# A change to a kernel

A Trainium2 kernel in raw Bass. Each change is traced through the code before it is run; then its result is given, and at the end why.

## The inputs

From the reference program:

~~~python
kernel_name = 'mk_decoder_preln_d1_seqx_r4_d495e4'
~~~

The reference program's inputs, by name, type and shape:

~~~text
x: float32 [2, 1024, 256]
ctx_1024: float32 [2, 154, 256]
fside_Bx16xSxS2_0: float32 [2, 16, 1024, 154]
mask_Bx16xSxS2_bk1: bool [2, 16, 1024, 154]
L0_attn_w_qkv: float32 [256, 768]
L0_attn_w_out: float32 [512, 256]
L0_attn_alpha: float32 [16]
L0_attn_beta: float32 [16]
L0_xattn_Wq: float32 [256, 1024]
L0_xattn_bq: float32 [1024]
L0_xattn_Wk: float32 [256, 1024]
L0_xattn_bk: float32 [1024]
L0_xattn_Wv: float32 [256, 1024]
L0_xattn_bv: float32 [1024]
L0_xattn_Wo: float32 [1024, 256]
L0_xattn_bo: float32 [256]
L0_ffn_gate_w: float32 [8, 256]
L0_ffn_gate_b: float32 [8]
L0_ffn_w1: float32 [8, 256, 352]
L0_ffn_b1: float32 [8, 352]
L0_ffn_w3: float32 [8, 256, 352]
L0_ffn_b3: float32 [8, 352]
L0_ffn_w2: float32 [8, 352, 256]
L0_ffn_b2: float32 [8, 256]
L0_ffn_sw1: float32 [256, 352]
L0_ffn_sb1: float32 [352]
L0_ffn_sw3: float32 [256, 352]
L0_ffn_sb3: float32 [352]
L0_ffn_sw2: float32 [352, 256]
L0_ffn_sb2: float32 [256]
~~~

## The kernel

This version passes the check below. Parts that the changes do not touch are left out, as marked.

~~~python
from collections import namedtuple
from contextlib import ExitStack
import numpy as np
import concourse.bass as bass
from concourse import mybir
ALU = mybir.AluOpType
ACT = mybir.ActivationFunctionType
AX = mybir.AxisListType
F32 = mybir.dt.float32
U8 = mybir.dt.uint8
I32 = mybir.dt.int32
U32 = mybir.dt.uint32
P = 128
B = 2
S = 1024
D = 256
N = B * S
# ... lines 18 to 24 left out
NE = 8
F = 352
# ... lines 27 to 29 left out
NS = (2 * N + NE * (P - 1)) // P
XW = D + 2
# ... lines 32 to 35 left out
NR = 8
class Signal:
    def __init__(self, sem, events):
        self.sem = sem
# ... lines 40 to 43 left out
    def next(self, event):
        self.count += 1
        assert self.at[event] == self.count, (event, self.count)
        return self.sem, 1
class Steps:
    def __init__(self, sem):
        self.sem = sem
        self.count = 0
    def next(self):
        self.count += 1
        return self.sem, 1
# ... lines 55 to 58 left out
    def wait_ge(self, sem, n):
        if n > self.past.get(id(sem), 0):
            self.engine.wait_ge(sem, n)
            self.past[id(sem)] = n
Use = namedtuple("Use", "i e empty filled drained")
# ... lines 64 to 113 left out
def decoder(nc, A, xs, out):
    with ExitStack() as ctx:
# ... lines 116 to 119 left out
        def signal(name, events):
            return Signal(sem(name), events)
        pb = ctx.enter_context(nc.psum_tensor("pb", [P, 8, 512], F32))
        full = [sem(f"full{i}") for i in range(8)]
        free = [sem(f"free{i}") for i in range(8)]
        bank = Banks()
        x = sb("x", [P, NT, D])
# ... lines 127 to 140 left out
        wo = sb("wo", [P, 8, D])
        bqk = sb("bqk", [P, 2, 8])
        bq8 = sb("bq8", [P, 8])
        boB = sb("boB", [P, D])
        bvT = sb("bvT", [P, 8])
        mx = sb("mx", [P, 4, 4, H])
        gw = sb("gw", [P, 2, 32])
        gl = sb("gl", [P, P])
        gbB = sb("gbB", [P, NE])
        iot = sb("iot", [P, NE])
        eoff = sb("eoff", [P, NE])
        slot = sb("slot", [P, NS])
        pace = sb("pace", [P, NS])
        need = sb("need", [P, NS], I32)
        tokid = sb("tokid", [P, NT], I32)
        b13 = sb("b13", [P, 2, 3])
        sw1 = sb("sw1", [P, 2, F])
        sw3 = sb("sw3", [P, 2, F])
        sw2 = sb("sw2", [P, 3, D])
        hA0 = sb("hA0", [P, 256])
        hZ = sb("hZ", [P, 3, 256])
        lg = sb("lg", [P, 4, NE])
        ga = sb("ga", [P, 4, NE])
        gm = sb("gm", [P, 4])
        o1 = sb("o1", [P, NT, NE])
        o2 = sb("o2", [P, NT, NE])
        gt = sb("gt", [P, 4, NE])
        cnt = sb("cnt", [P, 5, NE])
        posf = sb("posf", [P, 2, 4])
        pos = sb("pos", [P, NCH, 2, 4], I32)
        wsel = sb("wsel", [P, 2, 4])
        nti = sb("nti", [P, NE], I32)
        ntf = sb("ntf", [P, NE])
        end = sb("end", [P, NE])
        early = sb("early", [P, NE])
        ntf2 = sb("ntf2", [P, NS - NA])
        jump = sb("jump", [P, NE])
        sei = sb("sei", [P, 2, NS], I32)
        prow = sb("prow", [P, NE], I32)
        KV = sb("KV", [P, NE * 960])
        kT = KV[:, 0:2464].rearrange("p (b j n) -> p b j n", b=B, j=8)
        vm = [KV[:, a:a + 1024].rearrange("p (h n) -> p h n", h=H) for a in (2464, 3744)]
        vr = [KV[:, a:a + 256].rearrange("p (g n) -> p g n", g=4) for a in (3488, 4768)]
        eb = KV[:, 0:NE * 960]
        R3 = sb("R3", [P, 6544])
        wqkv = R3[:, 0:1536].rearrange("p (k n) -> p k n", k=2)
        wk = R3[:, 1536:3584].rearrange("p (k n) -> p k n", k=2)
        wv = R3[:, 3584:5632].rearrange("p (k n) -> p k n", k=2)
        fs = R3[:, 0:2 * 2464].rearrange("p (s h k) -> p s h k", s=2, h=H)
        mk = R3[:, 4928:4928 + 2 * 616].bitcast(U8).rearrange("p (s h k) -> p s h k", s=2, h=H)
        sb2B = R3[:, 6160:6416]
# ... lines 192 to 197 stand in the diff
        R2 = sb("R2", [P, 7168])
        ctxT = R2[:, 0:2 * B * SP].rearrange("p (k b n) -> p k b n", k=2, b=B)
        sel = R2[:, 4200:4328].rearrange("p (j n) -> p j n", j=4)
        selT = hZ[:, 0:2, :].rearrange("p m n -> p (m n)").rearrange("p (j n) -> p j n", j=4)
        pT = R2[:, 0:5120].rearrange("p (s t q) -> p s t q", s=2, t=10)
        oT = R2[:, 5120:7168].rearrange("p (j q) -> p j q", j=8)
        xsl = R2[:, 0:NR * XW].rearrange("p (s n) -> p s n", s=NR)
        xsT = R2[:, 2064:2576].rearrange("p (s k q) -> p s k q", s=2, k=2)
        sA = R2[:, 2576:3280].rearrange("p (s n) -> p s n", s=2)
        sZ = R2[:, 3280:3984].rearrange("p (s n) -> p s n", s=2)
        sT = R2[:, 3984:4752].rearrange("p (s m q) -> p s m q", s=2, m=3)
        cmp_ = R2[:, 4752:4752 + (NS - NA) * NE].rearrange("p (s n) -> p s n", s=NS - NA)
        se = R2[:, 4944:4944 + 2 * (NS - NA)].rearrange("p (i s) -> p i s", i=2)
        R1 = sb("R1", [P, 12288])
        qb = R1[:, 0:1024].rearrange("p (k n) -> p k n", k=2)
        kb = R1[:, 1024:2048].rearrange("p (k n) -> p k n", k=2)
        kvb = R1[:, 2048:3072].rearrange("p (k n) -> p k n", k=2)
        runs = [R1[:, a:a + 4096].rearrange("p (w j n) -> p w j n", w=2, j=4) for a in (3072, 8192)]
        tmps = [R1[:, 7168:8192], R2[:, 1024:2048]]
        den = R3[:, 5632:5632 + P]
        qT = R1[:, 0:2048].rearrange("p (j n) -> p j n", j=8)
        qTs = [oT] + [qT] * (NU - 1)
        att = [R1[:, a:a + 2464].rearrange("p (h k) -> p h k", h=H) for a in (4576, 2048, 7040)]
        wts = [KV[:, 5024:7584], R1[:, 9504:12064]]
        cmpA = R1[:, 12064:12064 + NA * NE].rearrange("p (s n) -> p s n", s=NA)
        seA = R1[:, 12192:12192 + 2 * NA].rearrange("p (i s) -> p i s", i=2)
        ew13 = R1[:, 0:NE * 1408]
        sY = R1[:, 11264:12288].rearrange("p (s n) -> p s n", s=4)
        in_id = sem("in_id")
        in_ctx = sem("in_ctx")
        in_bqk = sem("in_bqk")
        in_cst = sem("in_cst")
        in_bv = sem("in_bv")
        in_x = [sem(f"in_x{c}") for c in range(NCH)]
        in_wk = [sem(f"in_wk{n}") for n in range(2)]
        in_wqkv = sem("in_wqkv")
        in_wv = sem("in_wv")
        in_wout = sem("in_wout")
        in_wq = sem("in_wq")
        in_wo = sem("in_wo")
        in_sm = sem("in_sm")
        in_fs = [sem(f"in_fs{s}") for s in range(2)]
        in_mk = [sem(f"in_mk{s}") for s in range(2)]
        in_ew = sem("in_ew")
        in_ew2 = sem("in_ew2")
        in_row = [sem(f"in_row{i}") for i in range(NR)]
        to_xs = sem("to_xs")
        pad_xs = sem("pad_xs")
        base_out = sem("base_out")
        base_out3 = sem("base_out3")
        to_out = [sem(f"to_out{i}") for i in range(2)]
        zeroed = signal("zeroed", ["ones", "cnt", "pad0", "pad1"])
        stat = signal("stat", [(kc, i, n) for kc in NORMS for i in range(4) for n in range(2)])
        rooted = signal("rooted", [(kc, n) for kc in NORMS for n in range(4)])
        normed = signal("normed", NORMS)
        helped = signal("helped", SPLIT)
        decay = signal("decay", ["add", "recip", "max"])
        decexp = signal("decexp", [0])
        phi = signal("phi", [(c, *p) for c in range(NCH) for p in PHI])
        run = signal("run", [(c, v, j) for c in range(NCH) for blk in range(2) for v in range(2) for j in (blk, blk + 2)])
        carried = signal("carried", [0, 2])
        qks = signal("qks", [(c, f) for c in range(NCH) for f in range(2)])
        qkv = signal("qkv", [(c, f) for c in range(NCH) for f in range(2)])
        dened = signal("dened", range(NCH))
        bq = signal("bq", [0])
        masked = signal("masked", [(t, hs) for t in range(NT) for hs in heads_of(t)])
        topped = signal("topped", [(t, hs, n) for t in range(NT) for hs in heads_of(t) for n in range(3)])
        raised = signal("raised", range(NT))
        summed = signal("summed", range(NT))
        scaled = signal("scaled", [(t, hf) for t in range(NT) for hf in range(2)])
        xbo = signal("xbo", range(NU))
        xsb = signal("xsb", range(NCH))
        gatexp = signal("gatexp", range(NCH))
        gated = signal("gated", range(NCH))
        placed = signal("placed", range(NCH))
        second = signal("second", range(NCH))
        chain = Steps(sem("chain"))
        prows = signal("prows", [0])
        slots = signal("slots", ["early", "late"])
        hBs = signal("hBs", [(half, m) for half in range(2) for m in range(3)])
        hAs = signal("hAs", [(c, h, m) for c, h in SHARED if c != 2 for m in range(3)])
# ... lines 279 to 285 stand in the diff
            k, c = kc
            return bank[("pj", c, "q", 1) if k == 1 else ("q", 2 * c + 1, 7) if k == 2 else ("sm", c, 1, 2)]
        block = ctx.enter_context(nc.Block())
        @block.tensor
        def _(e):
            w = Waits(e)
            def turned(k, c):
                for h in range(2):
                    u = bank.take(("xnT", k, c, h))
                    w.wait_ge(in_id, 32)
                    w.wait_ge(normed.sem, normed[k, c])
                    if (k, c) in SPLIT:
                        w.wait_ge(helped.sem, helped[k, c])
                    w.wait_ge(free[u.e], u.empty)
                    b2 = NORMS.index((k, c)) % 2
                    for i in range(4):
                        ins = e.transpose(pb[:, u.i, i * P:(i + 1) * P], xn[:, b2, i, h * P:(h + 1) * P], ident[:, :])
                    ins.then_inc(full[u.i], 1)
            def await_xnT(k, c):
                for h in range(2):
                    u = bank["xnT", k, c, h]
                    w.wait_ge(free[u.i], u.drained)
            def keys(lo, hi):
                for j in range(lo, hi):
                    u = bank.take(("key", j))
                    w.wait_ge(in_ctx, 16)
                    w.wait_ge(in_wk[j // 4], 16)
                    w.wait_ge(free[u.e], u.empty)
                    for k in range(2):
                        ins = e.matmul(pb[:, u.i, 0:PW], wk[:, k, j * P:(j + 1) * P], ctxT[:, k, :, 0:SK],
                                       start=(k == 0), stop=(k == 1))
                    ins.then_inc(full[u.i], 1)
            def contents(b):
                w.wait_ge(in_ctx, 16)
                w.wait_ge(in_wv, 16)
                for n in range(2):
                    u = bank.take(("con", b, n))
                    w.wait_ge(free[u.e], u.empty)
                    for k in range(2):
                        ins = e.matmul(pb[:, u.i, :], ctxT[:, k, b, 0:P], wv[:, k, 512 * n:512 * n + 512],
                                       start=(k == 0), stop=(k == 1))
                    ins.then_inc(full[u.i], 1)
                u = bank.take(("con", b, 2))
                w.wait_ge(free[u.e], u.empty)
                for k in range(2):
                    for r in range(4):
                        ins = e.matmul(pb[32 * r:32 * r + 32, u.i, 0:256], ctxT[:, k, b, P:SP],
                                       wv[:, k, :].rearrange("p (g r n) -> p g r n", g=4, r=4)[:, :, r, :],
                                       start=(k == 0), stop=(k == 1))
                ins.then_inc(full[u.i], 1)
            def project(c, name, blk, col):
# ... lines 337 to 372 left out
            def mixed(c, between=None):
                w.wait_ge(in_wout, 16)
                for h in range(2):
# ... lines 376 to 379 left out
                    for t in (2 * h, 2 * h + 1):
                        d = bank["div", c, t]
                        w.wait_ge(free[d.i], d.drained)
                        for j in range(4):
                            ins = e.matmul(pb[:, u.i, t % 2 * D:t % 2 * D + D],
                                           runs[c % 2][:, 1, j, t * P:(t + 1) * P], wout[:, j, :],
# ... lines 386 to 399 left out
            def scores(u8):
                d = bank["key", 7]
                w.wait_ge(free[d.i], d.drained)
                for t in (2 * u8, 2 * u8 + 1):
                    for g, (lo, hi) in enumerate(TRIOS):
                        for j in range(lo, hi):
                            d = bank["q", u8, j]
                            w.wait_ge(free[d.i], d.drained)
# ... lines 408 to 428 left out
            def gate_turned(c):
                u = bank.take(("gateT", c))
                d = bank["gate", c]
                w.wait_ge(free[d.i], d.drained)
# ... lines 433 to 445 left out
            def product(u8, hf):
                b = u8 // 4
                uses = [u for g in range(2) for u in bank.take_pair(("av", u8, hf, g))]
                def turned_in(n):
                    d = bank["pT", u8, hf, n // 2]
                    w.wait_ge(free[d.i], d.drained)
# ... lines 452 to 463 left out
            def values(u8, between, amid=None):
                for n in range(3):
                    d = bank["con", B - 1, n]
                    w.wait_ge(free[d.i], d.drained)
# ... lines 468 to 479 left out
            def combined(u8):
                w.wait_ge(in_wo, 32)
                for q in range(2):
                    u = bank.take(("wo", u8, q))
                    w.wait_ge(free[u.e], u.empty)
                    for j in range(8):
                        d = bank["av", u8, j // 4, j // 2 % 2, 0]
                        w.wait_ge(free[d.i], d.drained)
                        ins = e.matmul(pb[:, u.i, 0:D], oT[:, j, q * P:(q + 1) * P], wo[:, j, :],
                                       start=(j == 0), stop=(j == 7))
                    ins.then_inc(full[u.i], 1)
            def combined_by_halves(u8):
                tiles = [bank.take(("wo", u8, q)) for q in range(2)]
                for hf in range(2):
                    for q, u in enumerate(tiles):
                        w.wait_ge(free[u.e], u.empty)
                        for j in range(4 * hf, 4 * hf + 4):
                            d = bank["av", u8, hf, j // 2 % 2, 0]
                            w.wait_ge(free[d.i], d.drained)
                            ins = e.matmul(pb[:, u.i, 0:D], oT[:, j, q * P:(q + 1) * P], wo[:, j, :],
# ... lines 500 to 524 left out
            def shared_out(c, half, amid=None):
                for i in range(2):
                    u = bank.take(("so", c, half, i))
                    w.wait_ge(free[u.e], u.empty)
                    for m, (lo, mw) in enumerate(MT):
                        w.wait_ge(hZs.sem, hZs[c, half, m])
                        ins = e.matmul(pb[:, u.i, 0:D], hZof[2 * c + half][0:mw, m, i * P:(i + 1) * P],
# ... lines 532 to 589 left out
            place(3)
            w_reg = {}
            def expert(s):
                w.wait_ge(slots.sem, slots["early" if s < NA else "late"])
                w_reg[s] = e.value_load(sei[0:1, 0, s:s + 1], min_val=0, max_val=NE - 1)
            def rows_turned(s):
                u = bank.take(("xsT", s))
                w.wait_ge(in_row[s % NR], 16 * (s // NR + 1))
                w.wait_ge(free[u.e], u.empty)
                for k in range(2):
                    ins = e.transpose(pb[:, u.i, k * P:(k + 1) * P], xsl[:, s % NR, k * P:(k + 1) * P], ident[:, :])
                ins.then_inc(full[u.i], 1)
            def hidden(s):
                d = bank["xsT", s]
                w.wait_ge(free[d.i], d.drained)
                w.wait_ge(in_ew, 304)
                for q in range(2):
                    u = bank.take(("hid", s, q))
                    w.wait_ge(free[u.e], u.empty)
                    for k in range(2):
                        ins = e.matmul(pb[:, u.i, 0:F], xsT[:, s % 2, k, :],
                                       ew13[:, bass.ds(w_reg[s] * 1408 + q * 704 + k * F, F)],
                                       start=(k == 0), stop=(k == 1))
                    ins.then_inc(full[u.i], 1)
            def hidden_turned(s):
                u = bank.take(("hT", s))
                w.wait_ge(hsilu.sem, hsilu[s])
                w.wait_ge(free[u.e], u.empty)
                for m, (lo, mw) in enumerate(MT):
                    ins = e.transpose(pb[0:mw, u.i, m * P:(m + 1) * P], sZ[:, s % 2, lo:lo + mw], ident[:, :])
                ins.then_inc(full[u.i], 1)
            def results(s):
                u = bank.take(("y", s))
                d = bank["hT", s]
                w.wait_ge(free[d.i], d.drained)
                w.wait_ge(in_ew2, 256)
                w.wait_ge(free[u.e], u.empty)
                for m, (lo, mw) in enumerate(MT):
                    ins = e.matmul(pb[:, u.i, 0:D], sT[0:mw, s % 2, m, :],
                                   ew2[0:mw, bass.ds(w_reg[s] * 768 + m * D, D)], start=(m == 0), stop=(m == 2))
                ins.then_inc(full[u.i], 1)
            rows_turned(0)
            shared_out(3, 0)
            for s in range(NS + 2):
                if s + 1 < NS:
                    rows_turned(s + 1)
                if s == 0:
                    expert(0)
                if s < NS:
                    hidden(s)
                if s + 1 < NS:
# ... lines 641 to 649 stand in the diff
            w = Waits(e)
            def turned(k, c):
                r = SLOT[k, c]
                n = NORMS.index((k, c))
                if n >= 3:
                    d = spent(NORMS[n - 3])
                    w.wait_ge(full[d.i], d.filled)
                for h in range(1 if n == 0 else 2):
                    u = bank["xnT", k, c, h]
                    w.wait_ge(full[u.i], u.filled)
                    e.copy(xnT[:, r, h, :], pb[:, u.i, :]).then_inc(free[u.i], 1)
            def normalise(k, c):
                n = NORMS.index((k, c))
                if n >= 2:
                    d = bank[("xnT", *NORMS[n - 2], 1)]
                    w.wait_ge(full[d.i], d.filled)
                    w.wait_ge(to_xs, 128 * sum(kc[0] == 3 for kc in NORMS[:n - 1]))
                w.wait_ge(rooted.sem, rooted[(k, c), 3])
                for i in range(2 if (k, c) in SPLIT else 4):
                    ins = e.activation(xn[:, n % 2, i, 0:D], x[:, 4 * c + i, :], ACT.Identity,
                                       bias=nm[:, n % 2, i:i + 1], scale=rs[:, n % 2, i:i + 1])
                ins.then_inc(*normed.next((k, c)))
            def keys(lo, hi):
                w.wait_ge(in_bqk, 16)
                for j in range(lo, hi):
                    u = bank["key", j]
                    w.wait_ge(full[u.i], u.filled)
                    e.activation(kT[:, :, j, :], pb[:, u.i, 0:PW].rearrange("p (b k) -> p b k", b=B), ACT.Identity,
                                 bias=bqk[:, 1, j:j + 1]).then_inc(free[u.i], 1)
            def contents(b):
                for n in range(2):
                    u = bank["con", b, n]
                    w.wait_ge(full[u.i], u.filled)
                    e.copy(vm[b][:, 8 * n:8 * n + 8, :], pb[:, u.i, :].rearrange("p (h n) -> p h n", h=8)
                           ).then_inc(free[u.i], 1)
                u = bank["con", b, 2]
                w.wait_ge(full[u.i], u.filled)
                e.copy(vr[b], pb[:, u.i, 0:256].rearrange("p (g n) -> p g n", g=4)).then_inc(free[u.i], 1)
            def scan(c, kinds):
                for name, blk in kinds:
                    u = bank["pj", c, name, blk]
                    w.wait_ge(full[u.i], u.filled)
                    if c or name == "q":
                        w.wait_ge(phi.sem, phi[c, name, blk] - 2)
                    tmp = tmps[blk]
                    e.activation(tmp[:, 0:512], pb[:, u.i, :], ACT.Exp)
                    e.activation(tmp[:, 512:1024], pb[:, u.i, :], ACT.Relu).then_inc(free[u.i], 1)
            def queries(u8):
                w.wait_ge(bq.sem, bq[0])
                if u8 == 1:
                    w.wait_ge(qks.sem, qks[3, 1])
# ... lines 701 to 730 left out
            def gate(c):
                d = bank["gateT", c]
                w.wait_ge(free[d.i], d.drained)
                e.activation(lg[:, :, :], lg[:, :, :], ACT.Exp).then_inc(*gatexp.next(c))
            def shared_silu(c, half):
                for m, (lo, mw) in enumerate(MT):
                    u = bank["sm", c, half, m]
                    w.wait_ge(free[u.i], u.drained)
                    z = hZof[2 * c + half][0:mw, m, :]
                    e.activation(z, z, ACT.Silu).then_inc(*hZs.next((c, half, m)))
            def shared_first(c, half):
                n = 2 * c + half
                for m, (lo, mw) in enumerate(MT):
                    u = bank["sm", c, half, m]
                    if n:
                        d = bank["sm", (n - 1) // 2, (n - 1) % 2, m]
                        w.wait_ge(free[d.i], d.drained)
# ... lines 748 to 838 left out
            for s in range(NS + 1):
                if s + 1 < NS:
# ... lines 841 to 843 left out
                if s < NS:
# ... lines 845 to 848 left out
        def _(e):
            w = Waits(e)
            def stats(k, c, lo=0, hi=4):
# ... lines 852 to 854 left out
                else:
                    d = bank[("mix", c, (hi - 1) // 2) if k == 2 else ("wo", 2 * c + (hi - 1) // 2, (hi - 1) % 2)]
                    w.wait_ge(free[d.i], d.drained)
# ... lines 858 to 864 left out
            def normalise(k, c):
# ... lines 866 to 871 left out
                for i in (2, 3):
                    ins = e.tensor_scalar(xn[:, n % 2, i, 0:D], x[:, 4 * c + i, :], rs[:, n % 2, i:i + 1],
                                          nm[:, n % 2, i:i + 1], ALU.mult, ALU.add)
# ... lines 875 to 877 left out
                e.tensor_scalar(dec2[:, :, :], dec2[:, :, :], 1.0, None, ALU.add).then_inc(*decay.next("add"))
                w.wait_ge(decay.sem, decay["add"])
# ... lines 880 to 882 left out
            def keys():
                w.wait_ge(in_bqk, 16)
                e.tensor_scalar(bq8[:, :], bqk[:, 0, :], 0.125, None, ALU.mult).then_inc(*bq.next(0))
            def phi_of(c, name, blk):
                u = bank["pj", c, name, blk]
                w.wait_ge(free[u.i], u.drained)
# ... lines 889 to 891 left out
            def times_value(c, blk):
# ... lines 893 to 895 left out
                e.tensor_tensor(kvb[:, blk, :], pb[:, u.i, :], kb[:, blk, :], ALU.mult).then_inc(free[u.i], 1)
            def running(c, v, blk):
# ... lines 898 to 904 left out
                if v:
                    d = bank["pj", c, "kv", blk]
                    w.wait_ge(free[d.i], d.drained)
                for f in range(2):
                    j = 2 * f + blk
                    e.tensor_tensor_scan(runs[c % 2][:, v, j, :], dec2[:, f, blk:blk + 1].broadcast_to([P, CT]),
                                         (kvb if v else kb)[:, blk, :], carry[:, v, j:j + 1] if c % 2 else 0.0,
                                         ALU.mult, ALU.add).then_inc(*run.next((c, v, j)))
# ... lines 913 to 923 left out
            def products(c, v):
# ... lines 925 to 928 left out
                for f in range(2):
                    r = runs[c % 2][:, v, 2 * f:2 * f + 2, :]
                    e.tensor_tensor(r, r, qb, ALU.mult).then_inc(*(qkv if v else qks).next((c, f)))
            def densum(c):
# ... lines 933 to 939 left out
                w.wait_ge(free[u.i], u.drained)
                e.reciprocal(den, den).then_inc(*dened.next(c))
            def divided(c):
                w.wait_ge(qkv.sem, qkv[c, 1])
                for t in range(4):
# ... lines 945 to 947 left out
                    e.tensor_tensor(r, pb[:, u.i, :].rearrange("p (j n) -> p j n", j=4), r, ALU.mult
# ... lines 949 to 956 left out
            def scores(t, groups=range(3)):
# ... lines 958 to 965 left out
                for g in groups:
# ... lines 967 to 971 left out
                    e.tensor_tensor(
                        att[t % 3][:, 2 * lo:2 * hi, :].rearrange("p (r h) k -> p r h k", r=2),
                        pb[:, u.i:u.i + 2, 0:n * SK].rearrange("p r (h k) -> p r h k", h=n),
                        fs[:, s, 2 * lo:2 * hi, :].rearrange("p (r h) k -> p r h k", r=2), ALU.mult
                    ).then_inc(free[u.i], 1)
            def mask(t, hs):
# ... lines 978 to 980 left out
                w.wait_ge(free[d.i], d.drained)
                e.scalar_tensor_tensor(out=att[t % 3][:, lo:hi, :], in0=mk[:, s, lo:hi, :], scalar=-BIG,
                                       in1=att[t % 3][:, lo:hi, :], op0=ALU.mult, op1=ALU.add
                                       ).then_inc(*masked.next((t, hs)))
            def top(t, hs):
# ... lines 986 to 990 left out
                e.tensor_scalar(mx[:, a4, 1, lo:hi], mx[:, a4, 0, lo:hi], -1.0e38, -BIG, ALU.is_le, ALU.mult
                                ).then_inc(*topped.next((t, hs, 1)))
                w.wait_ge(topped.sem, topped[t, hs, 1])
                e.scalar_tensor_tensor(out=mx[:, a4, 1, lo:hi], in0=mx[:, a4, 1, lo:hi], scalar=BIG,
                                       in1=mx[:, a4, 0, lo:hi], op0=ALU.mult, op1=ALU.subtract
# ... lines 996 to 1012 left out
            def attended(u8, qs=(0, 1)):
                w.wait_ge(xbo.sem, xbo[u8])
                for q in qs:
# ... lines 1016 to 1018 left out
                    e.tensor_tensor(x[:, t, :], pb[:, u.i, 0:D], x[:, t, :], ALU.add).then_inc(free[u.i], 1)
# ... lines 1020 to 1026 left out
            def gate(c, amid=None):
# ... lines 1028 to 1031 left out
                e.tensor_copy(xn[:, NORMS.index((3, c)) % 2, :, D].bitcast(I32), tokid[:, 4 * c:4 * c + 4]).then_inc(*chain.next())
# ... lines 1033 to 1039 left out
                step(e.tensor_tensor, lg[:, :, :], lg[:, :, :], per_token(gm[:, :]), ALU.mult)
# ... lines 1041 to 1043 left out
                for i, ox in enumerate((o1, o2)):
# ... lines 1045 to 1047 left out
                    step(e.tensor_tensor, gt[:, :, :], gt[:, :, :], per_expert(iot[:, :]), ALU.mult)
                    step(e.tensor_reduce, gm[:, :], gt[:, :, :], AX.X, ALU.max)
                    step(e.tensor_tensor, o, per_expert(iot[:, :]), per_token(gm[:, :]), ALU.is_equal)
                    step(e.tensor_tensor, gt[:, :, :], o, lg[:, :, :], ALU.mult)
                    step(e.tensor_reduce, wsel[:, i, :], gt[:, :, :], AX.X, ALU.add)
                    if i == 0:
                        step(e.scalar_tensor_tensor, out=ga[:, :, :], in0=o, scalar=-BIG, in1=ga[:, :, :],
                             op0=ALU.mult, op1=ALU.add)
                        if amid is not None:
                            amid()
                step(e.tensor_copy, xn[:, NORMS.index((3, c)) % 2, :, D + 1], wsel[:, 0, :])
# ... lines 1059 to 1061 left out
            def place(c):
# ... lines 1063 to 1072 left out
                w.wait_ge(free[u.i], u.drained)
                step(e.tensor_tensor, ga[:, :, :], ga[:, :, :], per_expert(eoff[:, :]), ALU.add)
                for i, ox in enumerate((o1, o2)):
                    step(e.tensor_tensor, gt[:, :, :], ga[:, :, :], ox[:, 4 * c:4 * c + 4, :], ALU.mult)
# ... lines 1077 to 1086 left out
            def shared_act(c, half):
# ... lines 1088 to 1090 left out
                for m, (lo, mw) in enumerate(MT):
                    u = bank["sm", c, half, m]
                    w.wait_ge(hAs.sem, hAs[c, half, m])
                    e.scalar_tensor_tensor(out=hZof[n][0:mw, m, :], in0=pb[0:mw, u.i, 256:512],
                                           scalar=b13[0:mw, 1, m:m + 1], in1=hA[m][0:mw, :], op0=ALU.add, op1=ALU.mult
                                           ).then_inc(free[u.i], 1)
            def shared_held(c, half):
                n = 2 * c + half
                await_hZ(n)
                for m, (lo, mw) in enumerate(MT):
                    u = bank["sm", c, half, m]
                    d = bank["sm", (n - 1) // 2, (n - 1) % 2, m]
                    w.wait_ge(free[d.i], d.drained)
# ... lines 1104 to 1107 left out
                    e.scalar_tensor_tensor(out=hZof[n][0:mw, m, :], in0=pb[0:mw, u.i, 256:512],
                                           scalar=b13[0:mw, 1, m:m + 1], in1=hA[m][0:mw, :], op0=ALU.add, op1=ALU.mult
                                           ).then_inc(free[u.i], 1)
            def shared_out(c, half):
                w.wait_ge(xsb.sem, xsb[c])
                for i in range(2):
# ... lines 1114 to 1116 left out
                    e.tensor_tensor(x[:, t, :], pb[:, u.i, 0:D], x[:, t, :], ALU.add).then_inc(free[u.i], 1)
# ... lines 1118 to 1206 left out
            step(e.tensor_tensor_scan, end[:, :], ones[:, 0:NE], ntf[:, :], 0.0, ALU.mult, ALU.add)
            step(e.tensor_scalar, jump[:, :], ntf[:, :], -1.0, float(RG // P), ALU.mult, ALU.add)
            step(e.tensor_tensor, cmpA, by_slot(slot[:, 0:NA], NA), by_end(end[:, :], NA), ALU.is_ge)
            step(e.tensor_reduce, seA[:, 0, :], cmpA, AX.X, ALU.add)
            step(e.tensor_tensor, cmpA, cmpA, by_end(jump[:, :], NA), ALU.mult)
            step(e.tensor_reduce, seA[:, 1, :], cmpA, AX.X, ALU.add)
            step(e.tensor_tensor, seA[:, 1, :], seA[:, 1, :], slot[:, 0:NA], ALU.add)
            step(e.tensor_scalar, seA[:, 1, :], seA[:, 1, :], float(P), None, ALU.mult)
# ... lines 1215 to 1222 left out
            step(e.scalar_tensor_tensor, out=need[:, 1:NA], in0=ntf2[:, 0:NA - 1], scalar=16.0, in1=pace[:, 0:NA - 1],
                 op0=ALU.mult, op1=ALU.add)
# ... lines 1225 to 1229 left out
            gate(3, lambda: shared_act(3, 0))
            shared_act(3, 1)
            place(3)
            step(e.tensor_tensor, ntf[:, :], n_e, eoff[:, :], ALU.add)
            w.wait_ge(chain.sem, chain.count)
            e.tensor_copy(prow[:, :], ntf[:, :]).then_inc(*prows.next(0))
            shared_out(3, 0)
            def late_ends():
                w.wait_ge(prows.sem, prows[0])
                step(e.scalar_tensor_tensor, out=ntf[:, :], in0=early[:, :], scalar=-float(P), in1=n_e,
                     op0=ALU.mult, op1=ALU.add)
                step(e.tensor_scalar, ntf[:, :], ntf[:, :], 127.0, None, ALU.add)
                step(e.tensor_copy, nti[:, :], ntf[:, :])
                step(e.tensor_single_scalar, nti[:, :], nti[:, :], 7, ALU.logical_shift_right)
                step(e.tensor_copy, ntf[:, :], nti[:, :])
                step(e.tensor_tensor_scan, end[:, :], ones[:, 0:NE], ntf[:, :], 0.0, ALU.mult, ALU.add)
            def late_jumps():
                step(e.tensor_scalar, jump[:, :], ntf[:, :], -1.0, float(RG // P), ALU.mult, ALU.add)
                step(e.tensor_tensor, jump[:, :], jump[:, :], early[:, :], ALU.subtract)
                step(e.tensor_tensor, jump[:, 0:NE - 1], jump[:, 0:NE - 1], early[:, 1:NE], ALU.add)
                step(e.tensor_tensor, cmp_, by_slot(slot[:, 0:NS - NA], NS - NA), by_end(end[:, :], NS - NA), ALU.is_ge)
                step(e.tensor_reduce, se[:, 0, :], cmp_, AX.X, ALU.add)
            def late_slots():
                step(e.tensor_tensor, cmp_, cmp_, by_end(jump[:, :], NS - NA), ALU.mult)
                step(e.tensor_reduce, se[:, 1, :], cmp_, AX.X, ALU.add)
                step(e.tensor_tensor, se[:, 1, :], se[:, 1, :], slot[:, 0:NS - NA], ALU.add)
                step(e.tensor_scalar, se[:, 1, :], se[:, 1, :], early[:, 0:1], float(P), ALU.add, ALU.mult)
                step(e.tensor_scalar, se[:, 0, :], se[:, 0, :], float(NE - 1), None, ALU.min)
                m = NS - NA - 1
                step(e.tensor_tensor, ntf2[:, 0:m], se[:, 0, 1:m + 1], se[:, 0, 0:m], ALU.is_gt)
                step(e.scalar_tensor_tensor, out=need[:, NA + 1:NS], in0=ntf2[:, 0:m], scalar=16.0,
                     in1=pace[:, NA:NS - 1], op0=ALU.mult, op1=ALU.add)
                w.wait_ge(chain.sem, chain.count)
                e.tensor_copy(sei[:, :, NA:NS], se).then_inc(*slots.next("late"))
            w.wait_ge(in_ew, 304)
            b_reg = {}
            def hidden(s):
                i2 = s % 2
                w.wait_ge(slots.sem, slots["early" if s < NA else "late"])
                b_reg[s] = e.value_load(sei[0:1, 0, s:s + 1], min_val=0, max_val=NE - 1)
                if s >= 2:
                    d = bank["hT", s - 2]
                    w.wait_ge(full[d.i], d.filled)
                u = bank["hid", s, 0]
                w.wait_ge(full[u.i], u.filled)
                e.tensor_tensor(sA[:, i2, :], pb[:, u.i, 0:F], eb[:, bass.ds(b_reg[s] * 960, F)], ALU.add
                                ).then_inc(free[u.i], 1)
                v = bank["hid", s, 1]
                w.wait_ge(full[v.i], v.filled)
                e.tensor_tensor(sZ[:, i2, :], pb[:, v.i, 0:F], eb[:, bass.ds(b_reg[s] * 960 + F, F)], ALU.add
                                ).then_inc(free[v.i], 1)
                w.wait_ge(free[u.i], u.drained)
                w.wait_ge(free[v.i], v.drained)
                e.tensor_tensor(sZ[:, i2, :], sZ[:, i2, :], sA[:, i2, :], ALU.mult).then_inc(*hmul.next(s))
            def results(s):
                u = bank["y", s]
# ... lines 1286 to 1296 stand in the diff
                if s == 0:
# ... lines 1298 to 1303 stand in the diff
                    late_jumps()
                if s == 4:
                    late_slots()
        @block.gpsimd
        def _(e):
            w = Waits(e)
            def add_bo(u8):
                w.wait_ge(in_wo, 32)
                for h in range(2):
                    d = bank["xnT", 2, u8 // 2, h]
                    w.wait_ge(free[d.i], d.drained)
                for t in (2 * u8, 2 * u8 + 1):
                    ins = e.tensor_tensor(x[:, t, :], x[:, t, :], boB[:, :], ALU.add)
                ins.then_inc(*xbo.next(u8))
            def rooting(k, c):
                n = NORMS.index((k, c))
                if n >= 2:
                    w.wait_ge(normed.sem, normed[NORMS[n - 2]])
                w.wait_ge(in_id, 32)
                w.wait_ge(stat.sem, stat[(k, c), 3, 1])
                mean, var = mv[:, n % 2, :, 0], mv[:, n % 2, :, 1]
                sd_, rs_, nm_ = sd[:, n % 2, :], rs[:, n % 2, :], nm[:, n % 2, :]
                e.tensor_tensor(sd_, var, cst[:, 0:1].broadcast_to([P, 4]), ALU.add).then_inc(*rooted.next(((k, c), 0)))
                e.tensor_tensor(nm_, mean, cst[:, 2:3].broadcast_to([P, 4]), ALU.mult).then_inc(*rooted.next(((k, c), 1)))
                w.wait_ge(rooted.sem, rooted[(k, c), 0])
                e.tensor_tensor(rs_, sd_, cst[:, 1:2].broadcast_to([P, 4]), ALU.pow).then_inc(*rooted.next(((k, c), 2)))
                w.wait_ge(rooted.sem, rooted[(k, c), 2])
                e.tensor_tensor(nm_, nm_, rs_, ALU.mult).then_inc(*rooted.next(((k, c), 3)))
            def scale(t):
                a4 = t % 4
                w.wait_ge(summed.sem, summed[t])
                w.wait_ge(zeroed.sem, zeroed[f"pad{t % 2}"])
                if t >= 2:
                    d = bank["pT", t // 2 - 1, 1, 4]
                    w.wait_ge(full[d.i], d.filled)
                main = wts[t % 2][:, 0:2048].rearrange("p (h k) -> p h k", h=H)
                rest = wts[t % 2][:, 2048:2560].rearrange("p (h k) -> p h k", h=H)
                for hf in range(2):
                    h8 = slice(8 * hf, 8 * hf + 8)
                    inv = mx[:, a4, 3, h8].rearrange("p (h a) -> p h a", a=1)
                    e.tensor_tensor(rest[:, h8, 0:SK - P], att[t % 3][:, h8, P:SK], inv.broadcast_to([P, 8, SK - P]),
                                    ALU.mult)
                    e.tensor_tensor(main[:, h8, :], att[t % 3][:, h8, 0:P], inv.broadcast_to([P, 8, P]), ALU.mult
                                    ).then_inc(*scaled.next((t, hf)))
            def scatter_rows(c, k, i):
                e.indirect_dma_start(
                    out=xs, out_offset=bass.IndirectOffsetOnAxis(ap=pos[:, c, k, i:i + 1].bitcast(U32), axis=0),
                    in_=xn[:, NORMS.index((3, c)) % 2, i, :], in_offset=None).then_inc(to_xs, 16)
            def second_weights(c):
                w.wait_ge(to_xs, 128 * c + 64)
                e.tensor_copy(xn[:, NORMS.index((3, c)) % 2, :, D + 1], wsel[:, 1, :]).then_inc(*second.next(c))
# ... lines 1355 to 1366 left out
                w.wait_ge(in_sm, 224)
                w.wait_ge(normed.sem, normed[3, c])
                if (3, c) in SPLIT:
                    w.wait_ge(helped.sem, helped[3, c])
                for t in range(4 * c, 4 * c + 4):
                    ins = e.tensor_tensor(x[:, t, :], x[:, t, :], sb2B, ALU.add)
                ins.then_inc(*xsb.next(c))
            e.memset(ones[:, :], 1.0).then_inc(*zeroed.next("ones"))
            e.memset(cnt[:, 4, :], 0.0).then_inc(*zeroed.next("cnt"))
            e.memset(wts[0][:, 2048:2560], 0.0).then_inc(*zeroed.next("pad0"))
            for kc in NORMS[0:6]:
                rooting(*kc)
            add_bo(0)
            d = bank["mix", 3, 1]
            w.wait_ge(full[d.i], d.filled)
            e.memset(wts[1][:, 2048:2560], 0.0).then_inc(*zeroed.next("pad1"))
            scale(0)
            for u8 in range(1, NU):
                gating = u8 >= 3 and u8 % 2
                if u8 == 2:
                    rooting(2, 2)
                if u8 == 7:
                    rooting(3, 2)
                scale(2 * u8 - 1)
                if u8 == 1:
                    add_bo(1)
                if 2 < u8 < 7 and u8 in BETWEEN:
                    rooting(*BETWEEN[u8])
                if u8 in (4, 6):
                    scatter(u8 // 2 - 2, u8 + 1)
                elif u8 < 7:
                    add_bo(u8 + 1)
                if gating:
                    add_sb2((u8 - 3) // 2)
                scale(2 * u8)
            scale(15)
            w.wait_ge(placed.sem, placed[2])
            w.wait_ge(to_xs, 128 * 2)
            for i in range(4):
                scatter_rows(2, 0, i)
            rooting(3, 3)
            second_weights(2)
            for i in range(4):
                scatter_rows(2, 1, i)
            add_sb2(3)
            w.wait_ge(placed.sem, placed[3])
            w.wait_ge(to_xs, 128 * 3)
            for i in range(4):
                scatter_rows(3, 0, i)
            second_weights(3)
            w.wait_ge(base_out, 64)
# ... lines 1418 to 1424 stand in the diff
                    w.wait_ge(to_out[(s - 1) % 2], added(s - 1))
                elif s:
                    e.wait_ge(to_out[(s - 1) % 2], v)
                if s == NA:
                    w.wait_ge(base_out3, 16)
                e.indirect_dma_start(
                    out=out, out_offset=bass.IndirectOffsetOnAxis(ap=xsl[:, s % NR, D:D + 1].bitcast(U32), axis=0),
                    in_=sY[:, s % 4, :], in_offset=None, compute_op=ALU.add).then_inc(to_out[s % 2], 16)
                if s < 4:
                    scatter_rows(3, 1, s)
        @block.sync
        def _(e):
            w = Waits(e)
            xv = A["x"].rearrange("b (t p) d -> p (b t) d", p=P)
            def fetch_side(t):
                s = t % 2
                if t >= 2:
                    d = bank["s", t - 2, 2, 0]
                    w.wait_ge(free[d.i], d.drained)
                e.dma_start(fs[:, s, :, :], A["fside"][t]).then_inc(in_fs[s], 16)
            def fetch_mask(t):
                s = t % 2
                if t >= 2:
                    w.wait_ge(masked.sem, masked[t - 2, heads_of(t - 2)[-1]])
                else:
                    for q in range(4):
                        d = bank["div", 3, q]
                        w.wait_ge(full[d.i], d.filled)
                e.dma_start(mk[:, s, :, :], A["mask"][t]).then_inc(in_mk[s], 16)
            for i in (0, 2):
                e.dma_start(x[:, i:i + 2, :], xv[:, i:i + 2, :]).then_inc(in_x[0], 16)
            wkv = A["L0_xattn_Wk"].rearrange("(k p) n -> p k n", p=P)
            e.dma_start(wk[:, :, 0:512], wkv[:, :, 0:512]).then_inc(in_wk[0], 16)
            e.dma_start(wqkv, A["L0_attn_w_qkv"].rearrange("(k p) n -> p k n", p=P)).then_inc(in_wqkv, 16)
            e.dma_start(x[:, 4:8, :], xv[:, 4:8, :]).then_inc(in_x[1], 16)
            e.dma_start(wk[:, :, 512:1024], wkv[:, :, 512:1024]).then_inc(in_wk[1], 16)
            e.dma_start(x[:, 8:12, :], xv[:, 8:12, :]).then_inc(in_x[2], 16)
            e.dma_start(wout[:, :, :], A["L0_attn_w_out"].rearrange("(k p) n -> p k n", p=P)).then_inc(in_wout, 16)
            e.dma_start(wv, A["L0_xattn_Wv"].rearrange("(k p) n -> p k n", p=P)).then_inc(in_wv, 16)
            e.dma_start(x[:, 12:16, :], xv[:, 12:16, :]).then_inc(in_x[3], 16)
            e.dma_start(wq[:, :, :], A["L0_xattn_Wq"].rearrange("(k p) n -> p k n", p=P)).then_inc(in_wq, 16)
            e.dma_start(wo[:, :, :], A["L0_xattn_Wo"].rearrange("(k p) n -> p k n", p=P)).then_inc(in_wo, 16)
            e.dma_start(boB[:, :], rows(A["L0_xattn_bo"], D)).then_inc(in_wo, 16)
            e.dma_start(bvT[:, :], A["bvT"]).then_inc(in_bv, 16)
            e.dma_start(gw[:, :, :], A["gateT"]).then_inc(in_sm, 16)
            e.dma_start(gbB[:, :], rows(A["L0_ffn_gate_b"], NE)).then_inc(in_sm, 16)
            e.dma_start(b13[:, :, :], A["b13"]).then_inc(in_sm, 16)
            e.dma_start(iot[:, :], A["iota"]).then_inc(in_sm, 16)
            e.dma_start(eoff[:, :], A["eoff"]).then_inc(in_sm, 16)
            e.dma_start(slot[:, :], A["slot"]).then_inc(in_sm, 16)
            e.dma_start(pace[:, :], A["pace"]).then_inc(in_sm, 16)
# ... lines 1476 to 1480 left out
            e.dma_start(sb2B, rows(A["L0_ffn_sb2"], D)).then_inc(in_sm, 16)
# ... lines 1482 to 1497 left out
            def fetch_eb(lo, hi):
                e.dma_start(eb[:, lo * 960:hi * 960], A["ebias"][:, lo * 960:hi * 960].broadcast_to(
                    [P, (hi - lo) * 960])).then_inc(in_ew, 16)
            def base(c, to):
                d = bank["so", c, 1, 1]
                w.wait_ge(free[d.i], d.drained)
                e.dma_start(out[c * CT:c * CT + CT, :].rearrange("(t p) d -> p t d", p=P),
                            x[:, 4 * c:4 * c + 4, :]).then_inc(to, 16)
            def read(s):
                if s >= NR:
                    w.wait_ge(to_out[s % 2], added(s - NR))
                v = e.value_load(sei[0:1, 1, s:s + 1], min_val=0, max_val=XROWS - P)
                e.dma_start(xsl[:, s % NR, :], xs[bass.ds(v, P), :]).then_inc(in_row[s % NR], 16)
# ... lines 1511 to 1543 left out
            for s in range(NR):
# ... lines 1545 to 1547 left out
            for ex in range(NE):
                v = e.value_load(prow[0:1, ex:ex + 1], min_val=ex * RG, max_val=ex * RG + N)
                e.dma_start(xs[bass.ds(v, P), :], A["pad"][ex * P:(ex + 1) * P, :]).then_inc(pad_xs, 16)
            base(3, base_out3)
            for s in range(NR, NA):
# ... lines 1553 to 1556 left out
            for s in range(NA, NS):
# ... lines 1558 to 1560 left out
            for s in (NS - 2, NS - 1):
                w.wait_ge(to_out[s % 2], added(s))
def layout(inputs):
# ... lines 1564 to 1567 left out
    o["L0_xattn_Wv"] = np.ascontiguousarray(a["L0_xattn_Wv"].reshape(D, H, 64)[:, ORDER]).reshape(D, 1024)
    o["bvT"] = np.ascontiguousarray(a["L0_xattn_bv"].reshape(H, 64)[CROSSED].reshape(8, P).T)
    o["L0_xattn_Wo"] = np.ascontiguousarray(a["L0_xattn_Wo"].reshape(H, 64, D)[CROSSED]).reshape(1024, D)
    ctx = a["ctx_1024"]
    ct = np.zeros((D, B, SP), ctx.dtype)
    ct[:, :, 0:SK] = ctx.transpose(2, 0, 1)
    o["ctxT"] = ct.reshape(D, B * SP)
# ... lines 1575 to 1585 left out
    b13[0, 0:F], b13[1, 0:F] = a["L0_ffn_sb1"], a["L0_ffn_sb3"]
# ... lines 1587 to 1597 left out
    o["pace"] = np.tile(16 * (np.arange(NS) // 2).astype(np.float32), (P, 1))
    o["slot"] = np.tile(np.arange(NS).astype(np.float32), (P, 1))
# ... lines 1600 to 1602 left out
    pad.view(np.int32)[:, D] = N + np.arange(15 * P, dtype=np.int32)
    o["pad"] = pad
    bias = np.zeros((NE, 960), np.float32)
    bias[:, 0:F], bias[:, F:2 * F], bias[:, 2 * F:] = a["L0_ffn_b1"], a["L0_ffn_b3"], a["L0_ffn_b2"]
# ... lines 1607 to 1609 left out
def kernel(**inputs):
# ... lines 1611 to 1617 left out
    out = nc.dram_tensor("out_0_dram", (ZROWS, D), F32, kind="ExternalOutput").ap()
# ... lines 1619 to 1621 left out
    return r.results[0]["out_0_dram"][0:N].reshape(B, S, D)
~~~

## The check

Each version is built for the chip and then run in the instruction-level simulator with its race detector on. The run must end, and the outputs must be finite and agree with the reference within bounds. A version can fail by a data race, a semaphore race, a deadlock, NaN or inf, wrong values, a read of memory that it has not written, or a refusal by the build. The simulator fills memory that was never written with NaN and refuses most reads of bytes that still belong to an earlier tile.

## Change 1, to the kernel above

~~~diff
--- before.py
+++ after.py
@@ -192,6 +192,7 @@
         tri = R3[:, 6416:6544]
         ew2 = R3[:, 0:NE * 768]
         wout = sb("wout", [P, 4, D])
+        yB = wout[:, 2:4, :]
         hA = [hA0[:, :], wout[:, 0, :], wout[:, 1, :]]
         hZ2 = wq[:, 0, 0:768].rearrange("p (m n) -> p m n", m=3)
         hZof = [hZ, hZ, hZ, hZ, hZ, hZ2, hZ, hZ2]
@@ -279,7 +280,7 @@
         hZs = signal("hZs", [(c, h, m) for c, h in SHARED for m in range(3)])
         hmul = signal("hmul", range(NS))
         hsilu = signal("hsilu", range(NS))
-        yrow = signal("yrow", range(NS))
+        weighed = signal("weighed", range(NS))
         def added(s):
             return 16 * (s // 2 + 1)
         def spent(kc):
@@ -641,9 +642,11 @@
                     expert(s + 1)
                 if s == 0:
                     shared_out(3, 1)
+                if s == NS:
+                    results(s - 2)
                 if 1 <= s <= NS:
                     hidden_turned(s - 1)
-                if s >= 2:
+                if s >= 2 and s != NS:
                     results(s - 2)
         @block.scalar
         def _(e):
@@ -1286,11 +1289,15 @@
                 w.wait_ge(full[u.i], u.filled)
                 if s >= 4:
                     w.wait_ge(to_out[s % 2], added(s - 4))
-                e.tensor_tensor(sY[:, s % 4, :], pb[:, u.i, 0:D], eb[:, bass.ds(b_reg[s] * 960 + 2 * F, D)], ALU.add
-                                ).then_inc(free[u.i], 1)
-                w.wait_ge(free[u.i], u.drained)
-                e.tensor_scalar(sY[:, s % 4, :], sY[:, s % 4, :], xsl[:, s % NR, D + 1:D + 2], None, ALU.mult
-                                ).then_inc(*yrow.next(s))
+                w.wait_ge(weighed.sem, weighed[s])
+                e.scalar_tensor_tensor(out=sY[:, s % 4, :], in0=pb[:, u.i, 0:D], scalar=xsl[:, s % NR, D + 1:D + 2],
+                                       in1=yB[:, s % 2, :], op0=ALU.mult, op1=ALU.add).then_inc(free[u.i], 1)
+            def weighed_bias(s):
+                if s >= 2:
+                    d = bank["y", s - 2]
+                    w.wait_ge(free[d.i], d.drained)
+                e.tensor_scalar(yB[:, s % 2, :], eb[:, bass.ds(b_reg[s] * 960 + 2 * F, D)], xsl[:, s % NR, D + 1:D + 2],
+                                None, ALU.mult).then_inc(*weighed.next(s))
             for s in range(NS + 2):
                 if s < NS:
                     hidden(s)
@@ -1298,6 +1305,8 @@
                     shared_out(3, 1)
                 if s >= 2:
                     results(s - 2)
+                if 1 <= s <= NS:
+                    weighed_bias(s - 1)
                 if s == 2:
                     late_ends()
                 if s == 3:
@@ -1418,7 +1427,8 @@
             for s in range(NS):
                 w.wait_ge(slots.sem, slots["early" if s < NA else "late"])
                 v = e.value_load(need[0:1, s:s + 1], min_val=16, max_val=16 * (NS + 4)) if s not in (0, 1, 2, NA) else None
-                w.wait_ge(yrow.sem, yrow[s])
+                d = bank["y", s]
+                w.wait_ge(free[d.i], d.drained)
                 if s >= 2:
                     w.wait_ge(to_out[s % 2], added(s - 2))
                 if s in (1, 2, NA):
~~~

### Trace

1. The hunks, in order.
 - Hunk 1: `yB = wout[:, 2:4, :]`, two rows of 256 floats that alias rows 2 and 3 of the `[P, 4, D]` weight tile.
 - Hunk 2: the signal `yrow` goes, and `weighed` with NS events takes its place.
 - Hunk 3 (tensor queue): at s == NS, `results(NS-2)` moves ahead of `hidden_turned(NS-1)`. This touches the order of `bank.take`.
 - Hunk 4 (vector): `results` becomes one `scalar_tensor_tensor` from PSUM into `sY`. A new `weighed_bias(s)` writes `yB[:, s % 2, :]`.
 - Hunk 5 (vector loop): `weighed_bias(s - 1)` is called for 1 <= s <= NS, after `results(s - 2)`.
 - Hunk 6 (gpsimd): the wait on `yrow` becomes a wait on `free[d.i]` at `d.drained` of bank `("y", s)`.

2. Sizes. NS = (2·2048 + 8·127) // 128 = 5112 // 128 = 39, so s runs 0..40 in the tensor and vector loops. `yB` adds no allocation. `sY` still has 4 slots, `xsl` has NR = 8, and `yB` has 2.

3. Is `yB` free when first written? The printed users of `wout` are its load, the `mixed` matmuls (`wout[:, j, :]`, j 0..3), and `hA`, which uses rows 0 and 1 only. Rows 2 and 3 are therefore last read by the matmuls of `mixed(3)`. The vector queue's `stats` for k == 2 waits on `bank[("mix", c, (hi - 1) // 2)]` drained, so it follows those reads for c = 3. The first `yB` write comes in expert iteration 1, after `full` of `hid(1, ...)`, which the tensor queue raises long after `mixed(3)`. The load is older still, because `mixed` waits `in_wout`. This closes.

4. Who writes `yB` before each read? Vector trips run as follows.
 - s = 0: `hidden(0)` and `shared_out(3, 1)`.
 - s = 1: `hidden(1)`, then `weighed_bias(0)` into slot 0, `weighed` = 1.
 - s = 2: `hidden(2)`; `results(0)` waits `weighed[0]` = 1 and reads slot 0; `weighed_bias(1)` fills slot 1, `weighed` = 2; then `late_ends`.
 - s = 3: `results(1)` needs 2. `weighed_bias(2)` then refills slot 0 after waiting for bank `("y", 0)` drained.
 - s = 20: `results(18)` needs 19, reached in trip 19. `weighed_bias(19)` waits on `y(17)`, drained earlier in trip 20.
 - s = 39: `results(37)`, needing 38 from trip 38; `weighed_bias(38)` waits `y(36)`, issued in trip 38.
 - s = 40: `results(38)` needs 39, reached in trip 39.
 `Signal.next` is called in the order 0..38, which fits its assertion. The Trainium skill's VectorE page warns that the pipeline flush does not make a same-engine read-after-write safe; the wait `w.wait_ge(weighed.sem, weighed[s])` supplies the order. Overwriting is held by the `free[d.i]` wait, because the instruction that reads slot s % 2 raises that very semaphore.

5. Does `weighed_bias` read `xsl` before its row lands? There is no direct wait on `in_row` on the vector queue. `rows_turned(s)` on the tensor queue waits `in_row[s % NR]`, the turned rows feed `hidden(s)`, and the vector queue waits `full` of `hid(s, 0)` in trip s. `weighed_bias(s)` runs in trip s + 1. The order is carried through semaphores, so the read is covered.

6. Can `xsl` slot s be refilled too early? `read(s + 8)` waits `to_out[s % 2]` at `added(s)`. That count needs the scatter of s, which needs `y(s)` drained, which follows both vector reads of the slot in program order and, for the bias, through the `weighed` wait. This closes.

7. Is `eb` loaded, and is the register valid? `w.wait_ge(in_ew, 304)` precedes the loop. `b_reg[s]` is loaded in trip s and last used in trip s + 1, one trip sooner than before. The offset e·960 + 704 with width 256 ends exactly at the record's 960.

8. Are the operands legal? `scalar_tensor_tensor` takes `in0` from PSUM, `in1` and a `[P, 1]` scalar from SBUF, all fp32 and all starting at partition 0. That is one tensor input from PSUM, the limit the skill's PSUM page gives for VectorE, and one SBUF tensor input. `tensor_scalar` has one SBUF tensor and a pointer scalar, both in quadrant 0, so no quadrant mismatch arises. The write goes to SBUF.

9. Is the arithmetic unchanged? The old form was (y + b2)·w. The new form is `in0`·scalar + `in1` = y·w + (b2·w), with `ALU.mult` first and `ALU.add` second. Column D + 1 is the weight in both; column D is the integer index. Only rounding differs.

10. Does the scatter see a finished `sY`? Formerly `free` came from the add and `yrow` from the later multiply. Now the single instruction that writes `sY` raises `free[u.i]` on completion, so a gpsimd wait at `d.drained` covers the data. Could another increment satisfy that count? Every printed refill of a bank waits `free[u.e]` at `u.empty` before it fills, and consumers raise `free` only after `full`. The inside of `Banks` is left out, but the number of increments per y use is one before and after, so `drained` keeps its meaning. A bank reused later raises the count further, which a greater-or-equal wait tolerates, and the reuse itself follows the drain.

11. Is `sY` slot reuse held? `results(s)` waits `to_out[s % 2]` at `added(s - 4)` for s >= 4, unchanged. Slot 3 overlaps `cmpA` and `seA` at 12064 and 12192, as it did, and the early slot chain ends with waits on `chain` before the rows can be fetched. The extra `weighed` wait only delays the write.

12. Does the tensor reorder close a cycle? At s = 39 the queue issues `results(37)`, then `hidden_turned(38)`; at s = 40, `results(38)`. `results(37)` needs `hT(37)` drained by ScalarE, and `hidden_turned(37)` was issued in trip 38. `hT(37)` needs `hsilu[37]`, which comes from `hmul[37]` in vector trip 37. None of this printed chain asks for `hT(38)`. The vector queue has `weighed[37]` from trip 38, so `y(37)` can drain. `hidden_turned(38)` then needs `hmul[38]` from vector trip 38, which lies ahead of `results(37)` on the vector queue. The scalar lines that copy `hT` into `sT` are left out; the slot they fill for 38 is 38 % 2 = 0, last read by `results(36)`, already issued in trip 38, while `results(37)` reads slot 1.

13. Can the swapped `take` meet a bank still held? The last takes are `hid(38, 0)`, `hid(38, 1)`, `hT(37)`, `y(36)`, `y(37)`, `hT(38)`, `y(38)`. If the eight banks are given in turn, `y(37)` takes the bank of `hid(37, 0)` and `hT(38)` that of `hid(37, 1)`, both drained in vector trip 37. The allocator is unseen, but consumers look uses up by key, so they follow the new order. No printed consumer of the earlier uses waits for the later ones.

14. Do leftovers of `yrow` remain? The one wait on it is replaced and the one producer removed. No other printed line names it.

15. Weighing: no fault is found. The riskiest new access is the overwrite and read of `yB`, two rows over a former weight tile. It is closed by `w.wait_ge(weighed.sem, weighed[s])` for reads, by the wait on `("y", s - 2)` drained for reuse, and by the drained `mix` banks for the first write. The remaining doubt lies in the unseen allocator and scalar loop around the last-trip swap. The forecast is that the version passes.

Verdict before the run: it passes the check (chance of passing: 90 in 100).

### Result

The version passed the check. It also gave the right result on a Trainium2 chip.

## Why change 1 passed

A near version failed with a data race:

~~~text
RaceCondition: Single-core race (core 0)
READ(wout) without proper synchronization with prior op WRITE(wout) which is DVE instruction #616, but this READ is only synchronized with DVE instructions through #614.
Prior Instruction I-7559 : DVE TensorScalarPtr out=[dt.float32@wout_set+512:[[1024, 128], [1, 256]]] in=[dt.float32@KV_set:R[DVE_tmp_7564][[7680, 128], [1, 256]], dt.float32@R2_set+773:[[7168, 128], [1, 1]]] op0=AluOpType.mult reverse0=False op1=AluOpType.bypass reverse1=False apply_transpose=False is_tensor_scalar_addr=False is_scalar_tensor_tensor=False is_tensor_tensor_scan=False negate_second_output=False  update:S[weighed]++1
[cut]
~~~

From that version to this one:

~~~diff
--- before.py
+++ after.py
@@ -282,5 +282,4 @@
         hsilu = signal("hsilu", range(NS))
         weighed = signal("weighed", range(NS))
-        yrow = signal("yrow", range(NS))
         def added(s):
             return 16 * (s // 2 + 1)
@@ -1286,6 +1285,4 @@
                 w.wait_ge(free[v.i], v.drained)
                 e.tensor_tensor(sZ[:, i2, :], sZ[:, i2, :], sA[:, i2, :], ALU.mult).then_inc(*hmul.next(s))
-                e.tensor_scalar(yB[:, i2, :], eb[:, bass.ds(b_reg[s] * 960 + 2 * F, D)], xsl[:, s % NR, D + 1:D + 2],
-                                None, ALU.mult).then_inc(*weighed.next(s))
             def results(s):
                 u = bank["y", s]
@@ -1295,5 +1292,11 @@
                 w.wait_ge(weighed.sem, weighed[s])
                 e.scalar_tensor_tensor(out=sY[:, s % 4, :], in0=pb[:, u.i, 0:D], scalar=xsl[:, s % NR, D + 1:D + 2],
-                                       in1=yB[:, s % 2, :], op0=ALU.mult, op1=ALU.add).then_inc(*yrow.next(s))
+                                       in1=yB[:, s % 2, :], op0=ALU.mult, op1=ALU.add).then_inc(free[u.i], 1)
+            def weighed_bias(s):
+                if s >= 2:
+                    d = bank["y", s - 2]
+                    w.wait_ge(free[d.i], d.drained)
+                e.tensor_scalar(yB[:, s % 2, :], eb[:, bass.ds(b_reg[s] * 960 + 2 * F, D)], xsl[:, s % NR, D + 1:D + 2],
+                                None, ALU.mult).then_inc(*weighed.next(s))
             for s in range(NS + 2):
                 if s < NS:
@@ -1303,4 +1306,6 @@
                 if s >= 2:
                     results(s - 2)
+                if 1 <= s <= NS:
+                    weighed_bias(s - 1)
                 if s == 2:
                     late_ends()
@@ -1423,5 +1428,6 @@
                 w.wait_ge(slots.sem, slots["early" if s < NA else "late"])
                 v = e.value_load(need[0:1, s:s + 1], min_val=16, max_val=16 * (NS + 4)) if s not in (0, 1, 2, NA) else None
-                w.wait_ge(yrow.sem, yrow[s])
+                d = bank["y", s]
+                w.wait_ge(free[d.i], d.drained)
                 if s >= 2:
                     w.wait_ge(to_out[s % 2], added(s - 2))
~~~

`yB` has two slots, so the write for row s must come after the read for row s - 2. Here `results(s - 2)` stands before `weighed_bias(s - 1)` in the vector loop. Slot 0 is written for row 0 in trip 1, read by `results(0)` in trip 2 and rewritten for row 2 in trip 3. `w.wait_ge(weighed.sem, weighed[s])` therefore covers the latest write to the slot. The wait on `bank["y", s - 2]` drained holds the rewrite back until that read has completed.

The near version wrote `yB[:, i2, :]` at the end of `hidden(s)`, ahead of `results(s - 2)` in the same trip. The message shows this: `wout_set+512` is slot 0, and `R2_set+773` is 2·258 + 257, so instruction I-7559 writes the bias of a row with s % 8 = 2, of which row 2 is the first. The reader is not named; it is likely `results(0)`, whose wait `weighed[0]` asks for a count of 1 and cannot cover the later write. It would read the wrong row's bias even if ordered.

The deciding rule is from the code: a wait or an explicit drain must cover the last write before the read. The VectorE page supports it: the pipeline flush alone does not make a same-engine read after write safe. The near version also raised only `yrow`, not `free[u.i]`; its effect is not run.

The trace in hindsight. The forecast was right. Step 4 decided it, by running the trips and holding the slot's reuse with the drained wait. One detail there is false: `weighed_bias(19)` waits on "y(17), drained earlier in trip 20"; `results(17)` is issued in trip 19, and trip 20 issues `results(18)`. The order still holds. Steps 12 and 13 rested partly on the unseen scalar loop and allocator, and step 11 on the left-out end of the early slot chain. The simulator pass settles that the last-trip swap does not deadlock there; the chip run separately gave the right result.

To carry over. When a bias product moves into a two-slot buffer, check that in program order the read of row s - 2 precedes the write that reuses its slot, that the read's wait covers the latest write, and that the rewrite waits for the read to complete.
